# Two-layer sequence model: conditioned attention, gated recurrence, routed experts, slot memory

A Trainium2 kernel in Tile, and a series of changes to it. Each change is traced through the code, then its result is given.

The first layer walks sixteen half-chunks `h` with four batch rows `b` each. `Staggered` runs `scores`, `turned`, `values` and `projected` of a unit 0, 3, 4 and 5 steps after it enters. At some steps with `b == 2` a `twisted` cycle is interleaved, and `prepared` builds constants for the second layer. The tensor engine fills PSUM banks dealt by `ps()` from the ring `AABBBCCC`; the scalar engine evaluates exponentials and Gelu, and the vector and gpsimd engines do the elementwise work and reductions. Semaphores follow from tile accesses, slots of one tag are taken in code order, `act` keeps scalar instructions in program order, and `pinned` does so for some vector and tensor instructions.

## The inputs

The reference program's inputs, by name, type and shape:

~~~text
x: float32 [32, 128, 128]
cond_1024: float32 [32, 128]
L0_cond_weight: float32 [128, 128]
L0_attn_W_qkv: float32 [128, 3072]
L0_attn_W_out: float32 [1024, 128]
L0_cond2_W_f: float32 [128, 128]
L0_cond2_b_f: float32 [128]
L0_cond2_W_i: float32 [128, 128]
L0_cond2_b_i: float32 [128]
L0_cond2_W_h: float32 [128, 128]
L0_cond2_b_h: float32 [128]
L0_ffn_cn_w1: float32 [128, 128]
L0_ffn_cn_b1: float32 [128]
L0_ffn_cn_w2: float32 [128, 64]
L0_ffn_cn_b2: float32 [64]
L0_ffn_cn_w3: float32 [64, 32]
L0_ffn_cn_b3: float32 [32]
L0_ffn_cn_w4: float32 [32, 1]
L0_ffn_cn_b4: float32 [1]
L0_ffn_gc_w1: float32 [128, 64]
L0_ffn_gc_b1: float32 [64]
L0_ffn_gc_w2: float32 [64, 32]
L0_ffn_gc_b2: float32 [32]
L0_ffn_gc_w3: float32 [32, 1]
L0_ffn_gc_b3: float32 [1]
L0_ffn_adaptive_range: float32 [1]
L1_cond_gate_w: float32 [384, 4]
L1_cond_gate_b: float32 [4]
L1_cond_time_w: float32 [128, 8]
L1_cond_time_b: float32 [8]
L1_cond_ew1: float32 [4, 128, 512]
L1_cond_eb1: float32 [4, 512]
L1_cond_ew2: float32 [4, 512, 128]
L1_cond_eb2: float32 [4, 128]
L1_cond_sw1: float32 [128, 512]
L1_cond_sb1: float32 [512]
L1_cond_sw2: float32 [512, 128]
L1_cond_sb2: float32 [128]
L1_attn_Wq: float32 [128, 128]
L1_attn_bq: float32 [128]
L1_attn_Wk: float32 [128, 128]
L1_attn_bk: float32 [128]
L1_attn_Wv: float32 [128, 128]
L1_attn_bv: float32 [128]
L1_attn_gamma: float32 [128]
L1_attn_beta: float32 [128]
L1_cond2_base_layer: float32 [128, 128]
L1_cond2_w1: float32 [128, 128]
L1_cond2_b1: float32 [128]
L1_cond2_w2: float32 [128, 2048]
L1_cond2_b2: float32 [2048]
L1_cond2_ln_g: float32 [128]
L1_cond2_ln_b: float32 [128]
L1_ffn_slot_init: float32 [64, 128]
L1_ffn_w1: float32 [256, 64]
L1_ffn_b1: float32 [64]
L1_ffn_w2: float32 [64, 64]
L1_ffn_b2: float32 [64]
L1_ffn_tau: float32 [1]
L1_ffn_Wih: float32 [384, 128]
L1_ffn_Whh: float32 [384, 128]
L1_ffn_bih: float32 [384]
L1_ffn_bhh: float32 [384]
L1_ffn_wq: float32 [128, 32]
L1_ffn_bq: float32 [32]
L1_ffn_wk: float32 [128, 32]
L1_ffn_bk: float32 [32]
L1_ffn_wv: float32 [128, 128]
L1_ffn_bv: float32 [128]
L1_ffn_ln_g: float32 [128]
L1_ffn_ln_b: float32 [128]
L1_ffn_wvp: float32 [128, 128]
L1_ffn_bvp: float32 [128]
L1_ffn_wo: float32 [128, 128]
L1_ffn_bo: float32 [128]
~~~

## The kernel

This version passes the check below. Parts that the changes do not touch are left out, as marked.

~~~python
import math
from contextlib import ExitStack
import numpy as np
import concourse.bacc as bacc
import concourse.bass as bass
import concourse.tile as tile
from concourse import mybir
from concourse.bass_utils import run_bass_kernel_spmd
F32 = mybir.dt.float32
BF16 = mybir.dt.bfloat16
U32 = mybir.dt.uint32
I32 = mybir.dt.int32
AF = mybir.ActivationFunctionType
ALU = mybir.AluOpType
AX = mybir.AxisListType
P = 128
B = 32
S = 128
D = 128
NT = B * S
CB = 4
CH = CB * S
NCH = NT // CH
NEG = -1e30
IMM = -3.0e38
LH = S // 3
def _rows(a):
    a = np.asarray(a)
    out = np.zeros((P, a.shape[1]), np.float32)
    out[: a.shape[0]] = a
    return out
def _col(v):
    v = np.asarray(v)
    return v.reshape(v.shape[0], 1)
def _rep(v, n=P):
    v = np.asarray(v).reshape(1, -1)
    return np.broadcast_to(v, (n, v.shape[1]))
def _const_causal():
    q, k = np.arange(P)[:, None], np.arange(P)[None, :]
    return np.where(k <= q, 0.0, NEG).astype(np.float32)
def _const_twist():
    t = np.zeros((P, P), np.float32)
    for j in range(P):
        t[(j + 64) % P, j] = 1.0 if j < 32 or j >= 96 else -1.0
    return t
def _const_headmask():
    p, j = np.arange(P)[:, None] % 32 // 8, np.arange(4)[None, :]
    return np.where(p == j, 1.0 / math.sqrt(8.0), 0.0).astype(np.float32)
def _const_rankmask():
    p, j = np.arange(P)[:, None] // 8 % 4, np.arange(4)[None, :]
    return (p == j).astype(np.float32)
def _const_reset():
    r = np.ones((P, CH), np.float32)
    r[:, ::S] = 0.0
    return r
def _const_before():
    e, j = np.arange(4)[:, None], np.arange(4)[None, :]
    return np.broadcast_to((j < e).astype(np.float32).reshape(1, 16), (2 * CB, 16))
EW = 512 + 512 + 4 + 1 + S
# ... lines 60 to 72 left out
def _packs(i):
# ... lines 74 to 78 left out
    base = [
        ("ident", np.eye(P, dtype=np.float32)),
        ("causal", _const_causal()),
        ("cond_w", g("L0_cond_weight")),
        ("condT", cond.T),
# ... lines 84 to 92 left out
        ("cn_b2", _col(np.tile(n0("cn_b2"), 2))),
        ("cn_b3", _col(np.tile(n0("cn_b3"), 2))),
# ... lines 95 to 109 left out
        ("f_b1", _col(np.tile(f("b1"), 2))),
# ... lines 111 to 127 left out
    mix = [
# ... lines 129 to 134 left out
        ("cn_w3", np.tile(n0("cn_w3"), (2, 1))),
        ("cn_w4", np.tile(np.broadcast_to(n0("cn_w4"), (32, P)), (2, 1))),
# ... lines 137 to 163 left out
    ffn = [
        ("f_w1a", f("w1")[:D]),
        ("f_w1b", np.tile(f("w1")[D:], (1, 2))),
        ("f_w2", np.tile(f("w2"), (2, 1))),
# ... lines 168 to 181 left out
class Staggered:
    def __init__(self, *lags):
        self.lags, self.items, self.t = lags, [], 0
    def push(self, *stages):
        self.items.append(stages)
        self._step()
    def older(self, *stages):
        self.items.append(stages)
        self._stages(range(1, len(self.lags)))
    def newest(self):
        self._stages(range(1))
        self.t += 1
    def _stages(self, ks):
        for k in ks:
            n = self.t - self.lags[k]
            if 0 <= n < len(self.items) and k < len(self.items[n]) and self.items[n][k]:
                self.items[n][k]()
    def _step(self):
        self._stages(range(len(self.lags)))
        self.t += 1
    def flush(self):
        for _ in range(max(self.lags)):
            self._step()
def program(ctx, tc, out, xT, packs, where):
    nc = tc.nc
    pinned = []
    class Pinned:
        def __init__(self, engine, pinned):
            self.engine, self.pinned = engine, pinned
        def __getattr__(self, name):
            f = getattr(self.engine, name)
            def call(*args, **kwargs):
                ins = f(*args, **kwargs)
                return tc.keep_in_program_order(ins) if self.pinned else ins
            return call
    pinned_g = []
    V, T, G, A = Pinned(nc.vector, pinned), Pinned(nc.tensor, pinned), Pinned(nc.gpsimd, pinned_g), nc.scalar
    wpool = ctx.enter_context(tc.tile_pool(name="weights", bufs=1))
    psum = ctx.enter_context(tc.tile_pool(name="psum", bufs=1, space=bass.MemoryType.PSUM))
    small = ctx.enter_context(tc.tile_pool(name="small", bufs=1))
    loaded = {}
    def load(name, pool, eng):
        ap = packs[name]
        t = pool.tile([P, ap.shape[1]], F32, tag="w_" + name, name="w_" + name, bufs=1)
        n = ap.shape[1]
        step = 2048
        for c0 in range(0, n, step):
            c1 = min(n, c0 + step)
            eng.dma_start(t[:, c0:c1], ap[:, c0:c1])
        loaded[name] = t
    def w(name):
        pack, rows, c0, n = where[name]
        return loaded[pack][:rows, c0 : c0 + n]
    RING = "AABBBCCC"
    turn = {"all": 0, "scores": 0}
    short = []
    def bank(tag):
        return psum.tile([P, 512], F32, tag="ps" + tag, name="ps", bufs=RING.count(tag))
    def ps():
        if short:
            return bank("C")
        turn["all"] += 1
        return bank(RING[(turn["all"] - 1) % 8])
    def ps_scores():
        turn["scores"] += 1
        return bank(RING[(turn["scores"] - 1) % 5])
    def mm(out_, lhsT, rhs, start=True, stop=True):
        T.matmul(out_, lhsT=lhsT, rhs=rhs, start=start, stop=stop)
    def inner(ap, n):
        return ap.unsqueeze(2).to_broadcast([ap.shape[0], ap.shape[1], n])
    def outer(ap, n):
        return ap.unsqueeze(1).to_broadcast([ap.shape[0], n, ap.shape[1]])
    def tt(eng, out_, a, b, op):
        eng.tensor_tensor(out_, a, b, op)
    X = wpool.tile([P, NT], F32, tag="X", name="X")
    load("base", wpool, nc.sync)
    for g in range(NCH):
        (nc.sync if g % 2 else nc.scalar).dma_start(X[:, bass.ts(g, CH)], xT[:, bass.ts(g, CH)])
    def col(g):
        return X[:, bass.ts(g, CH)]
    def b3(ap):
        return ap.rearrange("p (b s) -> p b s", s=S)
    def halves(ap):
        return ap.rearrange("p (u t) -> p u t", u=2)
    ident = w("ident")
    ones = w("ones")
    causal = w("causal")
    condT = w("condT")
    def stile(shape, name):
        return small.tile(shape, F32, tag=name, name=name)
    def rstd_of(var, shape, name, eps):
        t = stile(shape, name)
        V.tensor_scalar(t, var, eps, None, ALU.add)
        A.activation(t, t, AF.Sqrt)
        V.reciprocal(t, t)
        return t
# ... lines 278 to 297 left out
    def act(*args, **kwargs):
        return tc.keep_in_program_order(A.activation(*args, **kwargs))
    silu_c = stile([P, B], "silu_c")
    mpool = ctx.enter_context(tc.tile_pool(name="mixs", bufs=2))
    left, right = ExitStack(), ExitStack()
    apool = left.enter_context(tc.tile_pool(name="a0", bufs=2))
    tpool = ctx.enter_context(tc.tile_pool(name="t2", bufs=2, side="right"))
    qpool = right.enter_context(tc.tile_pool(name="a0q", bufs=2, side="right"))
    load("attn0", qpool, nc.gpsimd)
    load("attn0o", apool, nc.gpsimd)
    load("mix", wpool, nc.sync)
    load("moe", wpool, nc.sync)
    load("attn1", wpool, nc.sync)
    load("ffn", wpool, nc.sync)
    load("lowr", qpool, nc.sync)
    w_qkv, w_out = w("w_qkv"), w("w_out")
    twice16 = wpool.tile([P, 2, P], BF16, tag="twice16", name="twice16")
    for u in range(2):
        V.tensor_copy(halves(twice16[:, u, :]), outer(ident[:, bass.ts(u, 64)], 2))
    bars16 = wpool.tile([P, P], BF16, tag="bars16", name="bars16")
    V.tensor_scalar(bars16, ident, NEG, None, ALU.mult)
    causal16 = qpool.tile([P, 3, 64], BF16, tag="causal16", name="causal16", bufs=1)
    V.memset(causal16[:, 0], 0.0)
    V.tensor_copy(causal16[:, 1:3], outer(causal[:, 0:64], 2))
    zeros = wpool.tile([P, S], F32, tag="zeros", name="zeros")
    G.memset(zeros, 0.0)
    def const(name, src, scale):
        t = stile([P, 1], name)
        V.tensor_scalar(t, src, scale, None, ALU.mult)
        return t
    hb3 = const("hb3", w("gc_b3"), 0.5)
    hb4 = const("hb4", w("cn_b4"), 0.5)
    ar7 = const("ar7", w("arange"), 0.7)
    ar3 = const("ar3", w("arange"), 0.3)
    hTs, qks, vs, oTs = {}, {}, {}, {}
    def modulated(g):
        bs = slice(g * CB, (g + 1) * CB)
        xs = qpool.tile([P, CH], F32, tag="xs", name="xs", bufs=1)
        tt(G, b3(xs), b3(col(g)), inner(ysT[:, bs], S), ALU.mult)
        p = ps()
        mm(p, w("cond_w"), xs)
        hTs[g] = qpool.tile([P, CH], F32, tag="hT", name="hT")
        tt(V, b3(hTs[g]), b3(p), inner(dT[:, bs], S), ALU.mult)
    def projections(h):
        g, u = h // 2, h % 2
        qks[h], vs[h] = {}, {}
        def qk(i):
            c0 = (4 * u + i // 2) * P + (i % 2) * 1024
            p = ps()
            mm(p, w_qkv[:, c0 : c0 + P], hTs[g])
            t = qpool.tile([P, CH], F32, tag="qk", name="qk", bufs=16)
            act(t, p, AF.Copy, scale=1.0 if i % 2 else 0.125)
            qks[h][i] = t
        def vv(b):
            c0 = 2048 + u * 512
            p = ps()
            mm(p, hTs[g][:, bass.ts(b, S)], w_qkv[:, c0 : c0 + 512])
            t = apool.tile([P, 8, 64], F32, tag="v", name="v", bufs=8)
            act(t, p.rearrange("p (h d) -> p h d", d=64), AF.Copy)
            o = apool.tile([P, 4, 64], F32, tag="vo", name="vo", bufs=8)
            nc.sync.dma_start(o[64:P], t[0:64, 4:8])
            vs[h][b] = t, o
        return [lambda i=i: qk(i) for i in range(8)] + [lambda b=b: vv(b) for b in range(4)]
    def unit(h, b):
        g = h // 2
        cs = bass.ts(b, S)
        q2 = slice(b * S, b * S + 64), slice(b * S + 64, b * S + S)
        at = {}
        if b == 0:
            oTs[h] = apool.tile([P, 4, CH], F32, tag="oT", name="oT")
        def scores():
            two = [ps()[:, 0 : 3 * S].rearrange("p (c k) -> p c k", k=192) for par in range(2)]
            for par in range(2):
                mm(two[par], twice16[:, 0, :], outer(causal16.rearrange("p u k -> p (u k)"), 2), stop=False)
            for late in (1, 0):
                for slot in range(2):
                    for k in range(4):
                        par, side = k % 2, (k // 2 + k) % 2
                        r = slice(64 * par, 64 * par + 64)
                        i = 2 * slot + side
                        o = two[par][64 * side : 64 * side + 64, slot, slice(0, S) if late else slice(S, 192)]
                        mm(o, qks[h][2 * i][r, q2[late]], qks[h][2 * i + 1][r, cs if late else q2[0]], start=False, stop=not late and slot == 1)
            s = apool.tile([P, 6, S], F32, tag="s_sb", name="s_sb", bufs=5)
            m6 = apool.tile([P, 2, 2, 3], F32, tag="s_max6", name="s_max6", bufs=5)
            nm = apool.tile([P, 2, 2], F32, tag="s_max", name="s_max", bufs=5)
            for par in range(2):
                V.tensor_reduce(m6[:, par], two[par].rearrange("p c (n k) -> p c n k", k=64), AX.X, ALU.max, negate=True)
                tt(V, nm[:, par], m6[:, par, :, 0], m6[:, par, :, 1], ALU.min)
                tt(V, s[:, 4:6, bass.ts(par, 64)], two[par][:, :, S:192], inner(m6[:, par, :, 2], 64), ALU.add)
                for slot in range(2):
                    act(s[:, 2 * par + slot], two[par][:, slot, 0:S], AF.Exp, bias=nm[:, par, slot : slot + 1])
            act(s[:, 4:6], s[:, 4:6], AF.Exp)
            sm = apool.tile([P, 8], F32, tag="s_sum", name="s_sum", bufs=5)
            late, early = s[:, 0:4], s[:, 4:6].rearrange("p c (n k) -> p (c n) k", k=64)
            if h == 2 * NCH - 1 and b >= CB - 2:
                V.tensor_reduce(sm[:, 0:4], late, AX.X, ALU.add)
                V.tensor_reduce(sm[:, 4:8], early, AX.X, ALU.add)
                V.reciprocal(sm, sm)
                tt(V, late, late, inner(sm[:, 0:4], S), ALU.mult)
                tt(G, early, early, inner(sm[:, 4:8], 64), ALU.mult)
            else:
                half = apool.tile([P, 4, 64], F32, tag="s_half", name="s_half")
                tt(G, half, late[:, :, 0:64], late[:, :, 64:128], ALU.add)
                part = apool.tile([P, 8, 32], F32, tag="s_part", name="s_part")
                tt(G, part[:, 0:4], half[:, :, 0:32], half[:, :, 32:64], ALU.add)
                tt(G, part[:, 4:8], early[:, :, 0:32], early[:, :, 32:64], ALU.add)
                V.tensor_reduce(sm, part, AX.X, ALU.add)
                V.reciprocal(sm, sm)
                tt(G, late, late, inner(sm[:, 0:4], S), ALU.mult)
                tt(G, early, early, inner(sm[:, 4:8], 64), ALU.mult)
            at["s"] = s
        def turned():
            pT = apool.tile([P, 6, S], F32, tag="pT", name="pT", bufs=3)
            p = ps()
            for i in range(4):
                T.transpose(p[:, bass.ts(i, S)], at["s"][:, i, :], ident)
            act(pT[:, 0:4], b3(p), AF.Copy)
            p = ps()
            for i in range(2):
                T.transpose(p[:, bass.ts(i, S)], at["s"][:, 4 + i, :], ident)
            V.tensor_copy(pT[:, 4:6], b3(p)[:, 0:2])
            at["pT"] = pT
        def values():
            p = ps()
            (v, vo), pT = vs[h][b], at["pT"]
            for late in (1, 0):
                for i in range(4):
                    slot, side = i // 2, i % 2
                    for par in range(2):
                        o = p[64 * par : 64 * par + 64, i * S + 64 * late : i * S + 64 * late + 64]
                        r = slice(0, P) if late else slice(64 * par, 64 * par + 64)
                        vh = v[r, 4 * par + i, :] if late or not par else vo[r, i, :]
                        mm(o, vh, pT[r, 2 * par + slot if late else 4 + slot, bass.ts(side, 64)])
            V.tensor_copy(oTs[h][:, :, cs], b3(p))
        def projected():
            u = h % 2
            p = ps()
            for m in range(4):
                mm(p, w_out[:, bass.ts(4 * u + m, D)], oTs[h][:, m, :], start=(m == 0), stop=(m == 3))
            tt(V, col(g), col(g), p, ALU.add)
        return [scores, turned, values] + ([projected] if b == CB - 1 else [])
    Fs = {}
    def recurrence(g, three):
        bs = slice(g * CB, (g + 1) * CB)
        F = mpool.tile([P, CH], F32, tag="F", name="F", bufs=3)
        I, C, R = three
# ... lines 444 to 463 left out
        for b in range(CB):
            cs = bass.ts(b, S)
            V.tensor_tensor_scan(C[:, cs], F[:, cs], zeros, condT[:, g * CB + b : g * CB + b + 1], ALU.mult, ALU.add)
            V.tensor_tensor_scan(
                b3(R)[:, b, ::-1], b3(F)[:, b, ::-1], zeros, 1.0, ALU.mult, ALU.add
            )
        tt(G, I, I, R, ALU.mult)
# ... lines 471 to 474 left out
    def twisted(g0, cyc, turned):
# ... lines 476 to 479 left out
        def first():
            at["h1"] = []
            for g in gs:
                p = ps()
                mm(p, w("cn_w1"), Fs[g])
                h1 = mpool.tile([P, CH], F32, tag="h1", name="h1")
                act(h1, p, AF.Gelu, bias=w("cn_b1"))
                at["h1"].append(h1)
            if cyc == 0:
                gct = mpool.tile([P, nb], F32, tag="gct", name="gct")
                for k, g in enumerate(gs):
                    V.tensor_reduce(gct[:, k * CB : (k + 1) * CB], b3(Fs[g]), AX.X, ALU.add)
                V.tensor_scalar(gct, gct, 1.0 / S, None, ALU.mult)
                p = ps()
                mm(p[:64, :nb], w("gc_w1"), gct)
                at["g1"] = mpool.tile([64, nb], F32, tag="g1", name="g1")
                act(at["g1"], p[:64, :nb], AF.Gelu, bias=w("gc_b1"))
        def second():
            p = ps()
            for k in range(2):
                mm(p[64 * k : 64 * k + 64], w("cn_w2"), at["h1"][k])
            at["h2"] = mpool.tile([P, CH], F32, tag="h2", name="h2", bufs=1)
            act(at["h2"], p, AF.Gelu, bias=w("cn_b2"))
            if cyc == 0:
                p = ps()
                mm(p[:32, :nb], w("gc_w2"), at["g1"])
                at["g2"] = mpool.tile([32, nb], F32, tag="g2", name="g2")
                act(at["g2"], p[:32, :nb], AF.Gelu, bias=w("gc_b2"))
        def third():
# ... lines 509 to 512 left out
            at["h3"] = mpool.tile([64, CH], F32, tag="h3", name="h3", bufs=1)
            act(at["h3"], p[:64], AF.Gelu, bias=w("cn_b3"))
            if cyc == 0:
                p = ps()
                mm(p[:, :nb], w("gc_w3"), at["g2"])
                tg = mpool.tile([P, nb], F32, tag="tg", name="tg")
                act(tg, p[:, :nb], AF.Tanh, bias=hb3, scale=0.5)
                cBs[g0] = mpool.tile([P, nb], F32, tag="cB", name="cB")
                V.tensor_scalar(cBs[g0], tg, ar7, 0.1, ALU.mult, ALU.add)
        def fourth():
            two = [ps(), ps()]
            for k in range(2):
                r = slice(32 * k, 32 * k + 32)
                mm(two[k], w("cn_w4")[r], at["h3"][r])
            at["th"] = []
            for k, g in enumerate(gs):
                th = mpool.tile([P, CH], F32, tag="th", name="th")
                act(th, two[k], AF.Tanh, bias=hb4, scale=0.5)
                at["th"].append(th)
            at["TF"] = turned
            if cyc == 0:
# ... lines 534 to 536 left out
        def coupled():
            for k, g in enumerate(gs):
                th = at["th"][k]
                cB = cBs[g0][:, k * CB : (k + 1) * CB]
                V.scalar_tensor_tensor(b3(th), b3(th), ar3, inner(cB, S), ALU.mult, ALU.add)
                F, TF = Fs[g], at["TF"][k]
                if cyc < 2:
                    v = mpool.tile([P, CH], F32, tag="h1", name="v")
                    tt(G, v, th, F, ALU.mult)
                tt(V, th, th, TF, ALU.mult)
                tt(G if k else V, F, F, th, ALU.add)
                if cyc < 2:
                    tt(V if cyc == 0 else G, turned[k], TF, v, ALU.subtract)
                if cyc == 2:
                    tt(G, col(g), col(g), Fs[g], ALU.add)
        return [first, second, third, fourth, coupled]
    picks = {}
    table = packs["expert"].rearrange("p (e c) -> (p e) c", e=4)
    def routed(g0):
        nb = 2 * CB
        bs = slice(g0 * CB, g0 * CB + nb)
        def rt(shape, name, dt=F32):
            return mpool.tile(shape, dt, tag="r_" + name, name="r_" + name, bufs=1)
        seg = rt([P, 3, nb], "seg")
        x3 = X[:, g0 * CH : (g0 + 2) * CH].rearrange("p (b s) -> p b s", s=S)
        for k, (s0, s1) in enumerate(((0, LH), (LH, 2 * LH), (2 * LH, S))):
            V.tensor_reduce(seg[:, k, :], x3[:, :, s0:s1], AX.X, ALU.add)
        agg = rt([P, 3, nb], "agg")
        tt(V, agg[:, 1, :], seg[:, 0, :], seg[:, 2, :], ALU.add)
        tt(V, agg[:, 2, :], seg[:, 1, :], seg[:, 2, :], ALU.add)
# ... lines 567 to 590 left out
        eq = rt([nb, 4, 4], "eq")
        tt(V, gt, outer(gl, 4), inner(gl, 4), ALU.is_gt)
        tt(V, eq, outer(gl, 4), inner(gl, 4), ALU.is_equal)
        tt(V, eq, eq, w("before").rearrange("p (e j) -> p e j", j=4), ALU.mult)
        tt(V, gt, gt, eq, ALU.add)
# ... lines 596 to 606 left out
        hotx = rt([nb, 2, 4], "hotx")
        tt(V, hotx, hot, outer(w("experts"), 2), ALU.mult)
        V.tensor_reduce(pick[:, 0:2], hotx, AX.X, ALU.add)
        tt(V, hotx, hot, outer(gl, 2), ALU.mult)
        V.tensor_reduce(pick[:, 2:4], hotx, AX.X, ALU.add)
        wd = rt([nb, 4, nb], "wd")
        tt(V, wd, inner(pick, nb), outer(ident[:nb, :nb], 4), ALU.mult)
        yield
        yield
        p = ps()
        mm(p[:, : 4 * nb], ones[:nb, :], wd.rearrange("p e b -> p (e b)"))
        rows = small.tile([P, 2, nb], U32, tag=f"rows{g0}", name="rows")
# ... lines 619 to 622 left out
    def prepared():
        p = ps()
        mm(p[:, :B], w("a_w1"), aeT)
        ah = stile([P, B], "ah")
        act(ah, p[:, :B], AF.Gelu, bias=w("a_b1"))
        p = ps()
        for k in range(16):
            mm(p[:, bass.ts(k, B)], w("a_w2")[:, bass.ts(k, P)], ah)
        xab = mpool.tile([P, CH], F32, tag="h1", name="xab").rearrange("p (k b r) -> p k b r", k=2, r=8)
        for k in range(2):
            tt(
                V,
                xab[:, k].rearrange("p b r -> p r b"),
                p[:, bass.ts(k, 256)].rearrange("p (r b) -> p r b", b=B),
                inner(w("a_b2")[:, 8 * k : 8 * k + 8], B),
                ALU.add,
            )
        p = ps()
        for i in range(2):
            for k in range(2):
                T.transpose(
                    p[:, bass.ts(2 * i + k, P)], xab[:, i, 16 * k : 16 * k + 16, :].rearrange("p b r -> p (b r)"), ident
                )
        V.tensor_copy(xabT, p.rearrange("p (i k d) -> p i k d", k=2, d=P))
        smean = stile([P, 1], "smean")
        V.tensor_reduce(smean, w("f_slotT"), AX.X, ALU.add)
        V.tensor_scalar(smean, smean, 1.0 / NS, None, ALU.mult)
        p = ps()
        mm(p[:, 0:1], w("f_w1b"), smean)
        tt(V, cb1, p[:, 0:1], w("f_b1"), ALU.add)
        V.tensor_scalar(itau, w("f_tau"), -1.0, None, ALU.mult)
        tt(V, itau, itau, w("f_tau"), ALU.max)
        V.tensor_scalar(itau, itau, 0.1, None, ALU.add)
        V.reciprocal(itau, itau)
        V.tensor_scalar(b2t, w("f_b2"), itau, None, ALU.mult)
        tt(V, bg, w("f_bih"), w("f_bhh"), ALU.add)
        p = ps()
        for k in range(3):
            mm(p[:, bass.ts(k, NS)], w("f_whh")[:, bass.ts(k, P)], w("f_slotT"))
        for k in range(2):
            V.tensor_scalar(gh[:, k], p[:, bass.ts(k, NS)], bg[:, k : k + 1], None, ALU.add)
        V.tensor_scalar(ghn, p[:, 2 * NS : 3 * NS], w("f_bhh")[:, 2:3], 0.5, ALU.add, ALU.mult)
        p = ps()
        mm(p[:, :P], w("f_wvpT"), w("f_wo"))
        V.tensor_copy(wvo, p[:, :P])
        bx = stile([P, P], "cw2")
        V.tensor_scalar(bx, ones, w("f_bvp"), None, ALU.mult)
        p = ps()
        mm(p[:, :P], bx, w("f_wo"))
        tt(V, bvo, p[:, :P], w("f_bo"), ALU.add)
    NS = 64
# ... lines 674 to 683 left out
    NH = 2 * NCH
    modulated(0)
    for piece in projections(0):
        piece()
    pipe = Staggered(0, 3, 4, 5)
    turned = {}
    running = []
    for h in range(NH):
        pieces = projections(h + 1) if h + 1 < NH else []
        for b in range(CB):
            k = h - 6
            cycle = b == 2 and 0 <= k < NH - 7 and k % 4 < 3
            work = []
            if cycle:
                if k % 4 == 0:
                    turned = [tpool.tile([P, CH], F32, tag="t2", name="tw") for _ in range(2)]
                work = twisted(2 * (k // 4), k % 4, turned)
                work[0]()
            (pipe.older if cycle else pipe.push)(*unit(h, b))
            for gen in list(running):
                if next(gen, gen) is gen:
                    running.remove(gen)
            if b == 1 and h >= 3 and h % 2 == 1:
                gen = recurrence((h - 3) // 2, [apool.tile([P, CH], F32, tag="rec%d" % i, name="rec", bufs=1) for i in range(3)])
                next(gen)
                running.append(gen)
            if b == 0 and h % 2 == 0 and h + 2 < NH:
                modulated(h // 2 + 1)
            if h == NH - 1 and b == 2:
                pinned_g.append(True)
            if cycle and h == NH - 2:
                prepared()
            if b == 3 and k >= 0 and k % 4 == 2:
                running.append(routed(2 * (k // 4)))
            for i in range(3):
                if pieces:
                    pieces[3 * b + i]()
                if work:
                    work[i + 1]()
            if work:
                pinned.append(True)
                pipe.newest()
                work[4]()
                pinned.pop()
    right.close()
    xpool = ctx.enter_context(tc.tile_pool(name="l1x", bufs=1, side="right", reuse_waits="tile"))
    pool = None
    hmask = w("hmask")
    V1 = []
    def rest_opened():
        nonlocal pool
        left.close()
        pool = ctx.enter_context(tc.tile_pool(name="l1", bufs=1, reuse_waits="tile"))
        for i in range(2):
            v = pool.tile([P, 2 * CB, 8, 32], F32, tag=f"v{i}", name="v1")
            G.memset(v[:, :, :, 8:32], 0.0)
            G.memset(v[:, :, :, 8:9], 1.0)
            V1.append((v, pool.tile([P, CB, 8, 32], F32, tag=f"vo{i}", name="v1o")))
    XMs, Rs, MVs, prep = {}, {}, {}, {}
    known = set()
    short.append(True)
    def experts(g):
        xm = XMs[g] = xpool.tile([P, CH], F32, tag="xm", name="xm", bufs=3)
        rows, wB = picks[g - g % 2]
        at = {}
        def fetch(i):
            b, r = i // 2, i % 2
            k = g % 2 * CB + b
            ew = at["ew", i] = xpool.tile([P, EW], F32, tag="ew", name="ew", bufs=5)
            G.indirect_dma_start(ew, None, table, bass.IndirectOffsetOnAxis(ap=rows[:, r, k : k + 1], axis=0))
        def shared_in(k):
            p = bank("B")
            mm(p, w("sw1")[:, bass.ts(k, P)], col(g))
            hid = at["hid", k] = xpool.tile([P, CH], F32, tag="he", name="hid", bufs=5)
            act(hid, p, AF.Gelu_apprx_tanh, bias=w("sb1")[:, k : k + 1])
        def shared_out(k):
            hid = at["hid", k]
            if k == 0:
                at["p"] = bank("A")
            mm(at["p"], w("sw2")[:, bass.ts(k, D)], hid, start=(k == 0), stop=(k == 3))
            if k == 3:
                act(xm, at["p"], AF.Identity, bias=w("sb2"))
        def chosen_in(i):
            if ("ew", i) not in at:
                fetch(i)
            ew = at["ew", i]
            p = bank("B")
            for j in range(4):
                mm(p[:, bass.ts(j, S)], ew[:, bass.ts(j, P)], col(g)[:, bass.ts(i // 2, S)])
            he = at["he", i] = xpool.tile([P, 4, S], F32, tag="he", name="he", bufs=5)
            for j in range(4):
                act(he[:, j, :], p[:, bass.ts(j, S)], AF.Gelu_apprx_tanh, bias=ew[:, 1024 + j : 1025 + j])
        def chosen_out(i):
            b, r = i // 2, i % 2
            k = g % 2 * CB + b
            cs = bass.ts(b, S)
            if i % 4 == 0:
                at["y"] = bank("A")
# ... lines 782 to 785 left out
            t = xpool.tile([P, S], F32, tag="ye", name="ye", bufs=3)
            V.scalar_tensor_tensor(t, y, ew[:, 1028:1029], ew[:, 1029:EW], ALU.add, ALU.mult)
            V.scalar_tensor_tensor(xm[:, cs], t, wB[:, r, k : k + 1], xm[:, cs], ALU.mult, ALU.add)
        ins = [lambda k=k: shared_in(k) for k in range(4)] + [lambda i=i: chosen_in(i) for i in range(8)]
        outs = [lambda k=k: shared_out(k) for k in range(4)] + [lambda i=i: chosen_out(i) for i in range(8)]
        return ins, outs, [lambda i=i: fetch(i) for i in range(8)]
    def attention_inputs(g):
        xm = XMs[g]
        vf = mpool.tile([P, CB, D], F32, tag="h3", name="vf", bufs=1)
        qm = pool.tile([P, CB], F32, tag="qm", name="qm", bufs=2)
        for k in range(2):
            p = ps()
            p3 = p[:, : 2 * (D + 1)].rearrange("p (b d) -> p b d", d=D + 1)
            for e in range(2):
                mm(p3[:, e], xm[:, bass.ts(2 * k + e, S)], w("wv"))
            tt(V, vf[:, 2 * k : 2 * k + 2], p3[:, :, 0:D], outer(w("bv"), 2), ALU.add)
            V.tensor_scalar(qm[:, 2 * k : 2 * k + 2], p3[:, :, D], 0.0, None, ALU.not_equal)
        mask16 = pool.tile([P, CB, S], BF16, tag="mask16", name="mask16", bufs=2)
# ... lines 804 to 806 left out
        qT = pool.tile([P, CH], F32, tag="qT", name="qT", bufs=2)
        pk = ps()
        mm(pk, w("wk"), xm)
        kT = pool.tile([P, CH], F32, tag="kT", name="kT", bufs=2)
# ... lines 811 to 813 left out
        MVs[g] = pool.tile([P, CB, 2], F32, tag="mv", name="mv", bufs=2)
# ... lines 815 to 817 left out
        for b in range(CB):
            mm(p[:, bass.ts(b, S)], mask16[:, b, :], bars16)
        tt(V, mask16, b3(p), outer(causal, CB), ALU.add)
        yield
        p = ps()
        for b in range(CB):
            T.transpose(p[:, bass.ts(b, S)], xm[:, bass.ts(b, S)], ident)
        R = Rs[g] = pool.tile([P, CB, D], F32, tag="R", name="R", bufs=2)
        act(R, b3(p), AF.Copy)
        yield
        v, vo = V1[g % 2]
# ... lines 829 to 831 left out
    def attention(g, b):
        cs = bass.ts(b, S)
        q2 = slice(b * S, b * S + 64), slice(b * S + 64, b * S + S)
        qT, kT, mask16, qm = prep[g]
        at = {}
        def masks(hg):
            if hg == 0:
                at["km"] = pool.tile([P, 4, S], F32, tag="km", name="km")
                tt(G, at["km"], outer(kT[:, cs], 4), inner(hmask, S), ALU.mult)
                at["p"] = []
            p = ps_scores()
            mm(p[:, 0 : 2 * S], twice16[:, 1, :], outer(mask16[:, b], 2), stop=False)
            mm(p[:, 2 * S : 3 * S], twice16[:, 0, :], outer(mask16[:, b, 0:64], 2), start=False, stop=False)
            at["p"].append(p)
        def scores():
            for late in (1, 0):
                for hg in range(4):
                    r = slice(32 * hg, 32 * hg + 32)
                    for side in range(2):
                        p = at["p"][hg][64 * side : 64 * side + 64, 0 : 2 * S] if late else at["p"][hg][64 * side : 64 * side + 64, 2 * S : 3 * S]
                        keys = at["km"][r, 2 * side : 2 * side + 2, : S if late else 64]
                        mm(p, qT[r, q2[late]], keys, start=False, stop=not late)
        def highest(hg):
            if hg == 0:
                at["m6"] = pool.tile([P, 4, 6], F32, tag="s1m6", name="s1m6", bufs=2)
                at["nm"] = pool.tile([P, 4, 2], F32, tag="s1max", name="s1max", bufs=2)
            p = at["p"][hg][:, 0 : 3 * S].rearrange("p (c k) -> p c k", k=64)
            V.tensor_reduce(at["m6"][:, hg, :], p, AX.X, ALU.max, negate=True)
            if hg % 2:
                c = slice(hg - 1, hg + 1)
                tt(V, at["nm"][:, c], at["m6"][:, c, 0:4:2], at["m6"][:, c, 1:4:2], ALU.min)
        def weights(hg):
            if hg == 0:
                at["s"] = pool.tile([P, 12, S], F32, tag="s1", name="s1", bufs=2)
            for u in range(2):
                act(at["s"][:, 2 * hg + u, :], at["p"][hg][:, bass.ts(u, S)], AF.Exp, bias=at["nm"][:, hg, u : u + 1])
        def early(hg):
            p = at["p"][hg][:, 2 * S : 3 * S]
            tt(V, halves(at["s"][:, 8 + hg, :]), halves(p), inner(at["m6"][:, hg, 4:6], 64), ALU.add)
        def early_weights():
            if "e" not in at:
                act(at["s"][:, 8:12], at["s"][:, 8:12], AF.Exp)
            at["e"] = True
        def turned(c):
            p = at["t", c] = ps()
            for j in range(4):
                T.transpose(p[:, bass.ts(j, S)], at["s"][:, 4 * c + j, :], ident)
        def kept(c):
            if "pT" not in at:
                at["pT"] = pool.tile([P, 12, S], F32, tag="p1T", name="p1T", bufs=2)
            p = at["t", c]
            act(at["pT"][:, bass.ts(c, 4)], b3(p), AF.Copy)
        def values():
            p = at["v"] = ps()
            (v, vo), pT = V1[g % 2], at["pT"]
            for late in (1, 0):
                for hg in range(4):
                    for j in range(4):
                        side, u = j // 2, j % 2
                        o = p[32 * j : 32 * j + 32, hg * S + 64 * late : hg * S + 64 * late + 64]
                        r = slice(0, P) if late else slice(64 * u, 64 * u + 64)
                        k = 2 * hg + u if late else 8 + hg
                        vh = v[r, 2 * b + u, 2 * hg + side, :] if late or not u else vo[r, b, 2 * hg + side, :]
                        mm(o, vh, pT[r, k, 64 * side : 64 * side + 64])
        def valued():
            oS = mpool.tile([P, 4, S], F32, tag="th", name="oS")
            act(oS, b3(at["v"]), AF.Copy)
            at["o"] = oS
        def back():
            p = at["n"] = ps()
            for hg in range(4):
                T.transpose(p[:, bass.ts(hg, P)], at["o"][:, hg, :], ident)
        def sums():
            r = at["r"] = pool.tile([P, 16], F32, tag="rsum1", name="rsum1", bufs=2)
            V.reciprocal(r, at["n"].rearrange("p (h d) -> p h d", d=32)[:, :, 8])
        def normed():
            po = at["n"].rearrange("p (h d) -> p h d", d=32)
            o = pool.tile([P, 16, 8], F32, tag="o1", name="o1", bufs=2)
            V.scalar_tensor_tensor(o, po[:, :, 0:8], qm[:, b : b + 1], inner(at["r"], 8), ALU.mult, ALU.mult)
            Rb = Rs[g][:, b, :]
            tt(G, Rb, Rb, o.rearrange("p h d -> p (h d)"), ALU.add)
# ... lines 913 to 917 left out
    def moments(g, b):
        if (g, b) not in known:
            st = pool.tile([P, 6], F32, tag="st", name="st", bufs=2)
            V.bn_stats(st, Rs[g][:, b, :])
            V.bn_aggr(MVs[g][:, b, :], st)
        known.add((g, b))
    def root_of(var, name, eps):
        shape = [P, var.shape[1]]
        v, y, t = (pool.tile(shape, F32, tag=name + k, name=name, bufs=2) for k in "vyt")
        V.tensor_scalar(v, var, eps, None, ALU.add)
        V.tensor_scalar(t.bitcast(I32), v.bitcast(I32), 1, None, ALU.arith_shift_right)
        V.tensor_scalar(y.bitcast(I32), t.bitcast(I32), -1.0, float(0x5F3759DF), ALU.mult, ALU.add)
        for _ in range(3):
            tt(V, t, y, y, ALU.mult)
            V.scalar_tensor_tensor(t, t, -0.5, v, ALU.mult, ALU.mult)
            V.scalar_tensor_tensor(y, t, 1.5, y, ALU.add, ALU.mult)
        return y
    XCs, XNs, HSs, ALs, SIs, RZs, SNs, TKs, Ys, ATs = ({} for _ in range(10))
    W4 = CB * NS
    def s4(ap):
        return ap.rearrange("p (b s) -> p b s", s=NS)
    LWs = {}
    def layer_made(r):
        k, e = r // 2, slice(64 * (r % 2), 64 * (r % 2) + 64)
        rb = mpool.tile([P, CB, S], F32, tag="h3", name="rb", bufs=1)
        tt(G, rb[e], outer(xabT[e, 1, k, :], CB), inner(w("umask")[e], S), ALU.mult)
        yield
        two = [ps(), ps()]
        for i in range(2):
            e = slice(64 * (r % 2) + 32 * i, 64 * (r % 2) + 32 * i + 32)
            mm(two[i], xabT[e, 0, k, :], rb[e].rearrange("p b s -> p (b s)"))
        for i in range(2):
            lw = LWs[2 * r + i] = mpool.tile([P, CB, D], F32, tag="h1", name="lw")
            tt(V, lw, b3(two[i]), outer(w("a_base"), CB), ALU.add)
    def after_attention(g, alone=False):
        R, mv = Rs[g], MVs[g]
# ... lines 954 to 956 left out
        nm = pool.tile([P, CB], F32, tag="nmr", name="nmr", bufs=2)
# ... lines 958 to 970 left out
        xc = XCs[g] = mpool.tile([P, CH], F32, tag="F", name="xc", bufs=3)
# ... lines 972 to 980 left out
        xn = XNs[g] = pool.tile([P, CB, D + 1], F32, tag="xn", name="xn", bufs=2)
        G.memset(xn[:, :, D : D + 1], 1.0)
        p = ps()
        for b in range(CB):
            T.transpose(p[:, bass.ts(b, S)], xc[:, bass.ts(b, S)], ident)
        act(xn[:, :, 0:D], b3(p), AF.Copy)
    def hidden_alone(g):
        p = HSs[g, 0]
        HSs[g, 0] = mpool.tile([P, CH], F32, tag="h2", name="hs", bufs=1)
        act(HSs[g, 0][:NS], p[:NS], AF.Gelu, bias=cb1[:NS])
    def hidden(r):
        p = HSs[r]
        HSs[r] = mpool.tile([P, CH], F32, tag="h2", name="hs", bufs=1)
        act(HSs[r], p, AF.Gelu, bias=cb1)
    def routes_top(g):
        alone = (g, 0) in HSs
        e = slice(0, NS) if alone else slice(g % 2 * NS, g % 2 * NS + NS)
        hs = HSs[g, 0] if alone else HSs[g // 2]
        p = ps()
        for b in range(CB):
            mm(p[:, bass.ts(b, NS)], hs[e, bass.ts(b, S)], w("f_w2")[e])
        two = tpool.tile([P, CH], F32, tag="t2", name="lg").rearrange("p (k b s) -> p k b s", k=2, s=NS)
# ... lines 1003 to 1005 left out
        m8 = pool.tile([P, CB, 8], F32, tag="m8", name="m8", bufs=2)
# ... lines 1007 to 1012 left out
    def routes_exp(*gs):
        for g in gs:
            lg, mr = ALs[g]
            act(lg, lg, AF.Exp)
    def routes(g):
        lg, mr = ALs[g]
        tt(V, lg, lg, mr, ALU.mult)
        sm = pool.tile([P, CB], F32, tag="smr", name="smr")
        V.tensor_reduce(sm, lg, AX.X, ALU.add)
        V.reciprocal(sm, sm)
        al = pool.tile([P, CB, NS], F32, tag="al", name="al", bufs=2)
# ... lines 1024 to 1032 left out
        rd = pool.tile([P, 2], F32, tag="rd", name="rd")
        V.tensor_scalar(rd, p3[:, :, D], 1e-8, None, ALU.add)
        V.reciprocal(rd, rd)
        si = pool.tile([P, 2, D], F32, tag="si", name="si")
# ... lines 1037 to 1040 left out
        alT = ATs[g] = pool.tile([P, 2, S], F32, tag="alT", name="alT", bufs=2)
# ... lines 1042 to 1046 left out
        siT = SIs[g] = pool.tile([P, W4], F32, tag="siT", name="siT", bufs=2)
        act(siT, p[:, :W4], AF.Copy)
    def slots_new(g):
# ... lines 1050 to 1054 left out
        rz = pool.tile([P, 2, W4], F32, tag="rz", name="rz", bufs=2)
# ... lines 1056 to 1064 left out
        n = pool.tile([P, W4], F32, tag="n", name="n", bufs=2)
# ... lines 1066 to 1070 left out
        sn = SNs[g] = pool.tile([P, W4], F32, tag="sn", name="sn", bufs=2)
# ... lines 1072 to 1075 left out
        for k, (wt, bt) in enumerate((("f_wq", "f_bq"), ("f_wk", "f_bk"))):
            mm(p[:32, bass.ts(k, W4)], w(wt), sn)
            t = pool.tile([32, W4], F32, tag=wt, name="slot_qk")
# ... lines 1079 to 1083 left out
        sv = pool.tile([64, CB, D], F32, tag="svs", name="svs", bufs=2)
# ... lines 1085 to 1093 left out
        m = pool.tile([P, 2], F32, tag="sl_max", name="sl_max", bufs=2)
        V.tensor_reduce(m, p3, AX.X, ALU.max)
        s = pool.tile([P, 2, NS], F32, tag="sl_s", name="sl_s", bufs=2)
        tt(V, s, p3, inner(m, NS), ALU.subtract)
        TKs[g] = s, m, sv
    def slots_exp(*gs):
        for g in gs:
            act(TKs[g][0], TKs[g][0], AF.Exp, scale=float(32 ** -0.5))
    def slots_told(g):
# ... lines 1103 to 1115 left out
        pT = pool.tile([64, 2, P], F32, tag="sl_pT", name="sl_pT")
        act(pT, p[:64, : 2 * P].rearrange("p (q s) -> p q s", s=P), AF.Copy)
        y = Ys[g] = pool.tile([P, 2, D], F32, tag="y", name="y", bufs=2)
        act(y, p[:, 2 * D :].rearrange("p (q d) -> p q d", d=D), AF.Copy)
        yield
        ot = mpool.tile([P, CB, D], F32, tag="h1", name="ot")
# ... lines 1122 to 1133 left out
        mv = pool.tile([P, 2, 2], F32, tag="ymv", name="ymv", bufs=2)
        for q in range(2):
            st = pool.tile([P, 6], F32, tag="st", name="st", bufs=2)
# ... lines 1137 to 1146 left out
        yT = pool.tile([P, 2 * P], F32, tag="yT", name="yT")
# ... lines 1148 to 1152 left out
        sv = pool.tile([P, 2, D], F32, tag="sv", name="sv")
# ... lines 1154 to 1165 left out
    def beta_added(g):
        G.tensor_scalar(col(g), col(g), w("beta"), None, ALU.add)
    TURN, NP = 24 + 2 * CB, NCH // 2
    END = TURN * NP
    plan = {}
    def at(i, f, *args):
        plan.setdefault(i, []).append((f, args))
    at(24, routed, NCH - 4)
    at(26, routed, NCH - 2)
    def first_pieces():
# ... lines 1176 to 1178 left out
        def tick():
            for gen in list(running):
                if next(gen, gen) is gen:
                    running.remove(gen)
        def several(*fs):
            for f in fs:
                f()
        def cycle(g0, cyc, turned, k, n):
            several(*ins[k : k + n])
            for i, f in enumerate(twisted(g0, cyc, turned)):
                several(f, *outs[k + i : min(k + i + 1, k + n)])
# ... lines 1190 to 1195 left out
        gen = recurrence(NCH - 1, [apool.tile([P, CH], F32, tag="rec%d" % i, name="rec", bufs=1) for i in range(3)])
# ... lines 1197 to 1202 left out
        last = [tpool.tile([P, CH], F32, tag="t2", name="tw") for _ in range(2)]
# ... lines 1204 to 1245 left out
        def do(it, name, *args):
            if it:
                it[name](*args)
# ... lines 1249 to 1287 left out
    def steps(i):
        for gen in list(running):
            if next(gen, gen) is gen:
                running.remove(gen)
        for f, args in plan.get(i, []):
            gen = f(*args)
            if gen is not None and next(gen, gen) is not gen:
                running.append(gen)
# ... lines 1296 to 1328 left out
def build(inputs):
# ... lines 1330 to 1341 left out
    args = {
        n: nc.dram_tensor(n, a.shape, mybir.dt.from_np(a.dtype), kind="ExternalInput").ap() for n, a in arrays.items()
    }
    out = nc.dram_tensor("out_x", (B, S, D), F32, kind="ExternalOutput").ap()
# ... lines 1346 to 1349 left out
def kernel(**inputs):
    nc, arrays = build(inputs)
    r = run_bass_kernel_spmd(nc, [arrays], core_ids=[0])
    return r.results[0]["out_x"]
~~~

## The check

Each version is built for the chip and then run in the instruction-level simulator with its race detector on. The run must end, and the outputs must be finite and agree with the reference within bounds. A version can fail by a data race (a PSUM bank conflict among them), a semaphore race, a deadlock, NaN or inf, wrong values, a read of memory that it has not written, or a refusal by the build. The simulator fills memory that was never written with NaN and refuses most reads of bytes that still belong to an earlier tile. Tile gives a tile its slot at its first write; tiles of one tag take their slots in the order in which the code first writes them, while other ready work may be reordered; a deadlock over slots is found when the kernel is built.

## Change 1, to the kernel above

~~~diff
--- before.py
+++ after.py
@@ -725,6 +725,8 @@
                 pipe.newest()
                 work[4]()
                 pinned.pop()
+                if h == NH - 2:
+                    prepared()
     right.close()
     xpool = ctx.enter_context(tc.tile_pool(name="l1x", bufs=1, side="right", reuse_waits="tile"))
     pool = None
~~~

The change adds a call of `prepared` after `coupled` at `h == NH - 2`, and the call inside the cycle stays. Two things are to be checked: whether the tiles of both calls, `xab` in tag `h1` and the single-slot `ah`, `smean` and `cw2`, get slots without a circular wait, and whether a second run leaves `xabT`, `itau`, `b2t` and `gh` with the same values.

Every line up to `work[4]()` and every `ps()` count before it are those of the kernel above, which is given as passing. Later tiles cannot claim a slot of a tag ahead of earlier ones, so the in-cycle call keeps its banks and slots. At `h == 14`, `k` is 8 and `cyc` is 0. Tag `h1` is written by two `h1`, the first `xab`, two `v`, then the second `xab`. The `v` tiles are read by `tt(V if cyc == 0 else G, turned[k], TF, v, ALU.subtract)` and the first `xab` by four transposes, all before the new call. The first `ah` is read by 16 matmuls, `smean` and `cw2` by one each, also before it. The new call moves the ring on by seven banks, but each unit stage and projection piece after it reads its bank in the function that fills it, so no new wait points forward.

The line `V.tensor_scalar(itau, w("f_tau"), -1.0, None, ALU.mult)` restarts `itau` from its weight, so the later steps do not compound. `b2t` uses `w("f_b2")` and that `itau`, `gh` uses weights and `bg`, and `xabT` uses the rebuilt `xab`. After the loads no printed line writes the weights or `aeT` that all of these start from, so the second run stores the same values.

Verdict: it passes the check.

Result: the version passed the check.

## Change 2, on top of change 1

~~~diff
--- before.py
+++ after.py
@@ -185,9 +185,10 @@
     def push(self, *stages):
         self.items.append(stages)
         self._step()
-    def older(self, *stages):
+    def comes(self, *stages):
         self.items.append(stages)
-        self._stages(range(1, len(self.lags)))
+    def stages(self, *ks):
+        self._stages(ks)
     def newest(self):
         self._stages(range(1))
         self.t += 1
@@ -330,6 +331,7 @@
     ar7 = const("ar7", w("arange"), 0.7)
     ar3 = const("ar3", w("arange"), 0.3)
     hTs, qks, vs, oTs = {}, {}, {}, {}
+    on_vector = []
     def modulated(g):
         bs = slice(g * CB, (g + 1) * CB)
         xs = qpool.tile([P, CH], F32, tag="xs", name="xs", bufs=1)
@@ -411,7 +413,10 @@
             p = ps()
             for i in range(4):
                 T.transpose(p[:, bass.ts(i, S)], at["s"][:, i, :], ident)
-            act(pT[:, 0:4], b3(p), AF.Copy)
+            if on_vector:
+                V.tensor_copy(pT[:, 0:4], b3(p))
+            else:
+                act(pT[:, 0:4], b3(p), AF.Copy)
             p = ps()
             for i in range(2):
                 T.transpose(p[:, bass.ts(i, S)], at["s"][:, 4 + i, :], ident)
@@ -699,7 +704,12 @@
                     turned = [tpool.tile([P, CH], F32, tag="t2", name="tw") for _ in range(2)]
                 work = twisted(2 * (k // 4), k % 4, turned)
                 work[0]()
-            (pipe.older if cycle else pipe.push)(*unit(h, b))
+                pipe.comes(*unit(h, b))
+                on_vector.append(True)
+                pipe.stages(1)
+                on_vector.pop()
+            else:
+                pipe.push(*unit(h, b))
             for gen in list(running):
                 if next(gen, gen) is gen:
                     running.remove(gen)
@@ -711,14 +721,14 @@
                 modulated(h // 2 + 1)
             if h == NH - 1 and b == 2:
                 pinned_g.append(True)
-            if cycle and h == NH - 2:
-                prepared()
             if b == 3 and k >= 0 and k % 4 == 2:
                 running.append(routed(2 * (k // 4)))
             for i in range(3):
                 if pieces:
                     pieces[3 * b + i]()
                 if work:
+                    if i == 0:
+                        pipe.stages(2, 3)
                     work[i + 1]()
             if work:
                 pinned.append(True)
~~~

The change splits `older` into `comes` and `stages`, puts the cycle's `pT` copy on the vector engine, runs stages 2 and 3 after a projection piece, and leaves only the `prepared` call after `coupled`. Two things are to be checked: whether `xab` gets an `h1` slot freed by work already issued there, and whether the delayed `values` still finds its `pT` and `vs` tiles live.

At `h == 14`, `b == 2`, `k` is 8 and `cyc` is 0. Tag `h1` has two slots. Its tiles in this cycle are two `h1`, read by the two matmuls of `second`, and two `v`, each read by `tt(V if cyc == 0 else G, turned[k], TF, v, ALU.subtract)` in its own loop pass. The only `prepared` call stands after `work[4]()` and `pinned.pop()`, so all four readers precede `xab` in code order. The bank of the transposes that need `xab` comes later still, so `xab` waits on nothing behind it.

`t` is 58 there, and in a cycle step it rises only in `newest`. `pipe.stages(1)` fills `pT` for unit 55, and `pipe.stages(2, 3)` runs `values` of unit 54, whose `pT` was filled at step 57. With three slots, unit 55 needs only unit 52's tile released, which `values` read at step 56. `v` and `vo` have eight slots: `vv(0)` at step 58 is unit 60 and needs unit 52's, while unit 54's are needed back by unit 62 at step 59. Both stay live for the read.

Verdict: it passes the check.

Result: the version passed the check.

## Change 3, on top of change 2

~~~diff
--- before.py
+++ after.py
@@ -413,10 +413,7 @@
             p = ps()
             for i in range(4):
                 T.transpose(p[:, bass.ts(i, S)], at["s"][:, i, :], ident)
-            if on_vector:
-                V.tensor_copy(pT[:, 0:4], b3(p))
-            else:
-                act(pT[:, 0:4], b3(p), AF.Copy)
+            act(pT[:, 0:4], b3(p), AF.Copy)
             p = ps()
             for i in range(2):
                 T.transpose(p[:, bass.ts(i, S)], at["s"][:, 4 + i, :], ident)
~~~

The change makes `turned` copy the first four blocks of `pT` on the scalar engine always, leaving `on_vector` set but unread. Two things are to be checked: whether the copy, held in program order by `act`, waits only on work that can run before later scalar instructions, and whether every `pT` slot is released by a `values` stage that the split `stages` calls issue in time.

`act` hands its instruction to `tc.keep_in_program_order`, so in a cycle the copy follows the activations of `first` and precedes the `Copy` of the next projection piece. It reads a bank filled by four `T.transpose` from `at["s"]`, which `scores` wrote three steps earlier. The transposes, the readers of the bank's earlier tile and the activations ahead are all earlier in code order, and none needs an activation behind the copy. Later activations are delayed by it and never hold it. `on_vector` is appended and popped with no reader.

`pT` has three slots. Unit n first writes its tile at step n+3 and `values` reads it at step n+4; unit n+3 claims at step n+6, two steps after that read. At step 58 the cycle writes unit 55 by `pipe.stages(1)` and reads unit 54 by `pipe.stages(2, 3)` after one projection piece, so two tiles are live and unit 52's slot was released at step 56. `V.tensor_copy(pT[:, 4:6], b3(p)[:, 0:2])` still fills the last two blocks, so all six are written before `values`.

Verdict: it passes the check.

Result: the version passed the check.

## Change 4, on top of change 2

~~~diff
--- before.py
+++ after.py
@@ -317,9 +317,8 @@
         V.tensor_copy(halves(twice16[:, u, :]), outer(ident[:, bass.ts(u, 64)], 2))
     bars16 = wpool.tile([P, P], BF16, tag="bars16", name="bars16")
     V.tensor_scalar(bars16, ident, NEG, None, ALU.mult)
-    causal16 = qpool.tile([P, 3, 64], BF16, tag="causal16", name="causal16", bufs=1)
-    V.memset(causal16[:, 0], 0.0)
-    V.tensor_copy(causal16[:, 1:3], outer(causal[:, 0:64], 2))
+    causal16 = qpool.tile([P, 2, 64], BF16, tag="causal16", name="causal16", bufs=1)
+    V.tensor_copy(causal16, outer(causal[:, 0:64], 2))
     zeros = wpool.tile([P, S], F32, tag="zeros", name="zeros")
     G.memset(zeros, 0.0)
     def const(name, src, scale):
@@ -369,8 +368,6 @@
             oTs[h] = apool.tile([P, 4, CH], F32, tag="oT", name="oT")
         def scores():
             two = [ps()[:, 0 : 3 * S].rearrange("p (c k) -> p c k", k=192) for par in range(2)]
-            for par in range(2):
-                mm(two[par], twice16[:, 0, :], outer(causal16.rearrange("p u k -> p (u k)"), 2), stop=False)
             for late in (1, 0):
                 for slot in range(2):
                     for k in range(4):
@@ -547,7 +544,7 @@
                 F, TF = Fs[g], at["TF"][k]
                 if cyc < 2:
                     v = mpool.tile([P, CH], F32, tag="h1", name="v")
-                    tt(G, v, th, F, ALU.mult)
+                    tt(G if short else V, v, th, F, ALU.mult)
                 tt(V, th, th, TF, ALU.mult)
                 tt(G if k else V, F, F, th, ALU.add)
                 if cyc < 2:
@@ -562,6 +559,9 @@
         bs = slice(g0 * CB, g0 * CB + nb)
         def rt(shape, name, dt=F32):
             return mpool.tile(shape, dt, tag="r_" + name, name="r_" + name, bufs=1)
+        if not short:
+            yield
+            yield
         seg = rt([P, 3, nb], "seg")
         x3 = X[:, g0 * CH : (g0 + 2) * CH].rearrange("p (b s) -> p b s", s=S)
         for k, (s0, s1) in enumerate(((0, LH), (LH, 2 * LH), (2 * LH, S))):
~~~

The change shrinks `causal16` to two blocks, removes the mask matmul that opened `scores`, moves `v` in `coupled` to the vector engine outside `short`, and delays `routed` there by two yields. Two things are to be checked: whether a matmul with `start=True` still opens each `two` bank before the accumulating ones, and whether the causal mask still reaches columns 64 to 192 before `tensor_reduce`.

In the version it starts from, `mm(two[par], twice16[:, 0, :], ...)` used the default `start=True`. With it gone, `scores` issues 16 matmuls, eight per bank, and every one carries `start=False`. Before the first unit, `modulated(0)` and the twelve pieces of `projections(0)` call `ps()` 13 times over eight banks, and those matmuls write 512 columns with `start=True`.

The Trainium skill's PSUM page says that a matmul without the first flag adds wherever an earlier matmul left the written bit set. The first late score into `two[0]`, slot 0, side 0, therefore reads partitions 0 to 63, columns 0 to 127, of the tile that held the bank before. Those bytes belong to an earlier tile, and the simulator refuses the read; on the chip the score would carry stale sums.

A second fault stands behind it. `causal16` is written and no printed line reads it, so -1e30 never reaches columns 64 to 192, and `V.tensor_reduce` would include future keys. That reduce reads the bank after its matmuls, so the accumulation onto stale bytes is met first.

Verdict: it reads memory that it has not written, or goes out of bounds.

Result: the version read memory that it had not written, or went out of bounds.

~~~text
RuntimeError: Attempt to read data for psum tensor ps_219 (id: 16) accessed memory that's potentially conflicting with
  - ps_178 (line 240, 
~~~

## Change 5, on top of change 2

~~~diff
--- before.py
+++ after.py
@@ -317,9 +317,8 @@
         V.tensor_copy(halves(twice16[:, u, :]), outer(ident[:, bass.ts(u, 64)], 2))
     bars16 = wpool.tile([P, P], BF16, tag="bars16", name="bars16")
     V.tensor_scalar(bars16, ident, NEG, None, ALU.mult)
-    causal16 = qpool.tile([P, 3, 64], BF16, tag="causal16", name="causal16", bufs=1)
-    V.memset(causal16[:, 0], 0.0)
-    V.tensor_copy(causal16[:, 1:3], outer(causal[:, 0:64], 2))
+    causal16 = qpool.tile([P, 2, 64], BF16, tag="causal16", name="causal16", bufs=1)
+    V.tensor_copy(causal16, outer(causal[:, 0:64], 2))
     zeros = wpool.tile([P, S], F32, tag="zeros", name="zeros")
     G.memset(zeros, 0.0)
     def const(name, src, scale):
@@ -369,8 +368,6 @@
             oTs[h] = apool.tile([P, 4, CH], F32, tag="oT", name="oT")
         def scores():
             two = [ps()[:, 0 : 3 * S].rearrange("p (c k) -> p c k", k=192) for par in range(2)]
-            for par in range(2):
-                mm(two[par], twice16[:, 0, :], outer(causal16.rearrange("p u k -> p (u k)"), 2), stop=False)
             for late in (1, 0):
                 for slot in range(2):
                     for k in range(4):
@@ -378,7 +375,9 @@
                         r = slice(64 * par, 64 * par + 64)
                         i = 2 * slot + side
                         o = two[par][64 * side : 64 * side + 64, slot, slice(0, S) if late else slice(S, 192)]
-                        mm(o, qks[h][2 * i][r, q2[late]], qks[h][2 * i + 1][r, cs if late else q2[0]], start=False, stop=not late and slot == 1)
+                        mm(o, qks[h][2 * i][r, q2[late]], qks[h][2 * i + 1][r, cs if late else q2[0]], start=bool(late) and slot == 0, stop=False)
+            for par in range(2):
+                mm(two[par][:, :, 64:192], twice16[:, 0, :], outer(causal16.rearrange("p u k -> p (u k)"), 2), start=False)
             s = apool.tile([P, 6, S], F32, tag="s_sb", name="s_sb", bufs=5)
             m6 = apool.tile([P, 2, 2, 3], F32, tag="s_max6", name="s_max6", bufs=5)
             nm = apool.tile([P, 2, 2], F32, tag="s_max", name="s_max", bufs=5)
~~~

The change drops the zero block of `causal16`, lets the first late score matmuls open the banks, and accumulates the causal mask into columns 64 to 192 afterwards. Two things are to be checked: whether each bank and partition half of `two` gets its `start` before any other write and never again, and whether the mask matmul adds onto columns that the score matmuls have all written.

`start=bool(late) and slot == 0` is true for the first four of the 16 score matmuls. For `k` 0 to 3 the pairs of `par` and `side` are (0,0), (1,1), (0,1) and (1,0), so each bank's two halves are opened once, before any other write to them. A half is 64 partitions, two whole quadrants, and the Trainium skill's PSUM page limits the clear to one bank and the quadrants written. The clear of one half therefore leaves the other's bits alone. The remaining twelve matmuls have `start=False` and find their columns' bits clear, so they overwrite.

Late scores cover columns 0 to 128 of each slot, early ones 128 to 192. `two[par][:, :, 64:192]` lies inside these columns on all 128 partitions, so the mask matmul finds every bit set and adds. `twice16[:, 0, :]` repeats rows 0 to 63 of `causal16` on both halves, and its two 64-column blocks land on keys 64 to 128 of late queries and on the early columns. `tensor_reduce` follows and reads only written scores, with the mask added wherever a key can lie ahead of its query.

Verdict: it passes the check.

Result: the version passed the check.
